# A change to a kernel

A Trainium2 kernel in raw Bass. Each change is traced through the code before it is run; then its result is given, and at the end why.

## The inputs

The reference program's inputs, by name, type and shape:

~~~text
x: float32 [8, 128, 512]
ctx_4096: float32 [8, 128, 512]
mask_BxSxS2_ff0: float32 [8, 128, 128]
L0_attn_w1: float32 [512, 512]
L0_attn_w2: float32 [512, 512]
L0_attn_b2: float32 [512]
L0_attn_sparse_mask: float32 [512, 512]
L0_xattn_wq: float32 [512, 4096]
L0_xattn_wk: float32 [512, 1024]
L0_xattn_wv: float32 [512, 1024]
L0_xattn_wo: float32 [4096, 512]
L0_ffn_w1q: float32 [1376, 128]
L0_ffn_a1: float32 [2, 512]
L0_ffn_b1: float32 [1376, 2]
L0_ffn_w3q: float32 [1376, 128]
L0_ffn_a3: float32 [2, 512]
L0_ffn_b3: float32 [1376, 2]
L0_ffn_w2q: float32 [512, 344]
L0_ffn_a2: float32 [2, 1376]
L0_ffn_b2: float32 [512, 2]
~~~

## The kernel

This version passes the check below. Parts that the changes do not touch are left out, as marked.

~~~python
from contextlib import ExitStack
import numpy as np
import concourse.bass as bass
from concourse import mybir
F32 = mybir.dt.float32
F32R = mybir.dt.float32r
ALU = mybir.AluOpType
ACT = mybir.ActivationFunctionType
AX = mybir.AxisListType
P = 128
B, S, D = 8, 128, 512
KC = D // P
TOK = B * S
HALF = TOK // 2
QH, KV, DK = 32, 8, 128
HG = QH // KV
FF = 1376
FQ = FF // 4
FT = (FQ + P - 1) // P
EPS = 1e-5
RANK = 2
LORA_SCALE = 0.5
STK = 96
LOWEST = -3.4e38
SLOTS = KV * B
TE = HG + 1
CH_A, CH_CTX = 8, 8
CH0 = CH_A + CH_CTX
CH_PAIR, CH_EVEN = 20, 11
NCH = CH0 + KV // 2 * CH_PAIR
WK, WQ = 0, 1
WV = WQ + HG
RING = 4
LAG = 3
FIRST, BODY = 2, 16
TURNS = 3
SPLIT_AT = [[[0], [1], [2], [3], [4, 5], [6, 7], [8], [9, 10]],
            [[0], [1], [2], [3], [4], [5], [6], [7, 8]]]
def first_chunk(g):
    return CH0 + CH_PAIR * (g // 2) + CH_EVEN * (g % 2)
def place_of(c):
    p, i = (c - CH0) // CH_PAIR, (c - CH0) % CH_PAIR
    g, i = (2 * p, i) if i < CH_EVEN else (2 * p + 1, i - CH_EVEN)
    if i < WV:
        return g, ("k", 0) if i == WK else ("q", i - WQ)
    if g % 2 == 0 and i < WV + 2:
        return g, ("v", i - WV)
    return g, ("o", i - WV - 2 * (g % 2 == 0))
def tiles_of(n):
    if n == -1:
        return list(range(TE)) + [TE, TE + 1]
    half = {3: (n + 5) // 4, 0: (n + 4) // 4, 1: (n + 3) // 4, 2: (n + 2) // 4}[n % 4]
    if half >= 2 * KV:
        return []
    return [TE * half + e for e in {3: [0, 1], 0: [2], 1: [3], 2: [4]}[n % 4]]
def chunks_of(n):
    if n >= SLOTS - B:
        return []
    g = n // B + 1
    return [first_chunk(g) + i for i in SPLIT_AT[g % 2][n % B]]
def decoder_block(nc, stream, x, mask, consts, spmask, b2, w1q, w3q, w2q, a_cols, bg_rows, bu_rows,
                  a2_cols, b2_rows, out):
    with ExitStack() as ctx:
        def sem(name):
            return ctx.enter_context(nc.semaphore(name))
        def sb(scope, name, shape, dt=F32):
            return scope.enter_context(nc.sbuf_tensor(name, shape, dt))
        ps = ctx.enter_context(nc.psum_tensor("ps", [P, 8, 512], F32))
# ... lines 69 to 158 left out
        g2_raw = sb(r3, "g2_raw", [P, FT, D])
        bd_raw = sb(r3, "bd_raw", [STK, D])
        gs_h = sb(r3, "gs_h", [P, FT, HALF], F32R)
        v_s = sb(r3, "v_s", [STK, HALF], F32R)
        g2_h = sb(r3, "g2_h", [P, FT, D], F32R)
        bd_s = sb(r3, "bd_s", [STK, D], F32R)
# ... lines 165 to 167 left out
        gsum = sb(r3, "gsum", [P, FT, HALF])
        lacc0 = sb(r3, "lacc0", [P, RANK + 1, HALF])
        sil = sb(r3, "sil", [P, 2, HALF])
        gate = sb(r3, "gate", [P, 2, HALF])
        prod = sb(r3, "prod", [P, HALF])
        g2_l = sb(r3, "g2_l", [P, FT, D], F32R)
# ... lines 174 to 176 left out
        lacc1 = sb(r3, "lacc1", [P, RANK + 1, HALF])
        lacc = [lacc0, lacc1]
# ... lines 179 to 199 left out
        womm, accd = sem("womm"), sem("accd")
        in_ff = [sem(f"in_ff{i}") for i in range(4)]
        a_hi, a_lo, g_hi, g_lo = sem("a_hi"), sem("a_lo"), sem("g_hi"), sem("g_lo")
        bs_hi, bg_lod, bu_lod = sem("bs_hi"), sem("bg_lod"), sem("bu_lod")
        g2_hi, g2_lo = sem("g2_hi"), sem("g2_lo")
        bd_hi, bd_lo, seld = sem("bd_hi"), sem("bd_lo"), sem("seld")
        t3, t3_hi, t3_lo, xsum = sem("t3"), sem("t3_hi"), sem("t3_lo"), sem("xsum")
        xs_hid, xs_lod = sem("xs_hid"), sem("xs_lod")
        umm, u_hid, u_lod = sem("umm"), sem("u_hid"), sem("u_lod")
        gu, sild, gated, gsd, gs_hid, gs_lod = (sem("gu"), sem("sild"), sem("gated"), sem("gsd"),
                                                sem("gs_hid"), sem("gs_lod"))
        l_dve, prodd, l_pool, l_sum = sem("l_dve"), sem("prodd"), sem("l_pool"), sem("l_sum")
        l_hid, l_lod, vm, v3_hi, v3_lo = (sem("l_hid"), sem("l_lod"), sem("vm"), sem("v3_hi"),
                                          sem("v3_lo"))
        down, outd, stored = sem("down"), sem("outd"), [sem(f"stored{i}") for i in range(4)]
        def three(pe, dst, a_hi, a_lo, b_hi, b_lo, first, last):
            pe.matmul(dst, a_hi, b_hi, start=first, stop=False)
            pe.matmul(dst, a_hi, b_lo, start=False, stop=False)
            return pe.matmul(dst, a_lo, b_hi, start=False, stop=last)
        def f(ap):
            return ap.bitcast(F32)
        def at(value, per_turn, turn):
            return value if turn is None else turn * per_turn + value
        def chunk_dst(c):
            if c < CH_A:
                return (w2_h, w2_l)[0][:, c // 2] if c % 2 else w1_h[:, c // 2], \
                    w2_l[:, c // 2] if c % 2 else w1_l[:, c // 2]
            if c < CH0:
                k, hf = (c - CH_A) // 2, (c - CH_A) % 2
# ... lines 229 to 233 left out
            if kind == "o":
                return wo_h[:, g % 2, i, :], wo_l[:, g % 2, i, :]
            pair = (wk_h[:], wk_l[:]) if kind == "k" else (wq_h[:, i], wq_l[:, i])
            return tuple(p.rearrange("p k c -> p (k c)") for p in pair)
        def chunk_src(c):
            src = stg[:, c % RING, :]
            if c >= CH0 and place_of(c)[1][0] == "v":
                return src.rearrange("p (k c) -> p k c", k=KC)
            return src
        def values_of(n):
            b = n % B
            return (vo_h[:, b, :], vo_l[:, b, :]) if n // B % 2 else (ve_h[:, b % 2, :], ve_l[:, b % 2, :])
        def makes_values(n):
            return n < SLOTS and n // B % 2 == 0
        def value_count(n):
            return B * (n // (2 * B)) + (n % B + 1 if n // B % 2 == 0 else B)
        turns_a = [(1, 0), (1, 1)]
        for b in range(B + LAG):
            turns_a += [(1, b + 2)] * (b + 2 < B) + [(2, b - LAG)] * (b >= LAG)
        place_a = {t: i for i, t in enumerate(turns_a)}
        early_tiles = {B - 1: [0], B: [1, 2], B + 1: [3, 4], B + 2: [5, 6]}
        PRE = 4
        def early_chunks(b):
            rest = CH0 + CH_EVEN - CH_A - PRE
            return range(CH_A + PRE + rest * b // (B + LAG), CH_A + PRE + rest * (b + 1) // (B + LAG))
        UPS = FT * 4
        TAIL = SLOTS - B + 2
        LATE = TAIL + 1
        t3_bank = [7, 2, 7, 2, 7, 7, 7, 7]
        down_bank = [4, 5, 7, 4, 5, 7, 4, 0]
        def up_of(i):
            t = i % UPS // 4
            return i // UPS, t, i % 4, min(P, FQ - t * P)
        loop_slots = range(FIRST, FIRST + BODY)
        tail_slots = range(FIRST + BODY * TURNS, SLOTS + 2)
        TPT, CPT, VPT = TE * BODY // 4, CH_PAIR, B
        block = ctx.enter_context(nc.Block())
        @block.sync
        def _(sp):
            def load_chunk(c, turn=None, src=None):
                if c >= RING:
                    if c - RING < CH_A:
                        sp.wait_ge(wlo, c - RING + 1)
                    else:
                        sp.wait_ge(chunk_lo, at(c - RING - CH_A + 1, RING, turn))
                sp.dma_start(stg[:, c % RING, :], stream[c] if src is None else src)\
                  .then_inc(in_stg[c % RING], 16)
            for c in range(RING):
                load_chunk(c)
            sp.dma_start(cst[:], consts).then_inc(in_cst, 16)
            for b in range(2):
                sp.dma_start(xres[:, b, :], x[b]).then_inc(in_x[b], 16)
# ... lines 286 to 300 left out
            sp.wait_ge(tile_mm, TE * 2 * KV)
            sp.wait_ge(vmm, SLOTS // 2)
            sp.wait_ge(chunk_lo, NCH - CH_A)
            sp.dma_start(a_raw[:], a_cols.rearrange("(k p) c -> p k c", p=P)).then_inc(in_ff[0], 16)
            sp.dma_start(g1_raw[:], w1q).then_inc(in_ff[0], 16)
            sp.dma_start(g3_raw[:], w3q).then_inc(in_ff[0], 16)
            sp.dma_start(bg_raw[:], bg_rows).then_inc(in_ff[1], 16)
            sp.dma_start(bu_raw[:], bu_rows).then_inc(in_ff[1], 16)
            sp.dma_start(a2c[:], a2_cols).then_inc(in_ff[3], 16)
            sp.wait_ge(womm, SLOTS - B)
            sp.dma_start(g2_raw[:, 0:FT - 1, :], w2q[0:(FT - 1) * P].rearrange("(t p) n -> p t n", p=P))\
              .then_inc(in_ff[2], 16)
            sp.dma_start(g2_raw[0:FQ - (FT - 1) * P, FT - 1, :], w2q[(FT - 1) * P:FQ]).then_inc(in_ff[2], 16)
            sp.dma_start(bd_raw[:], b2_rows).then_inc(in_ff[2], 16)
            for b in range(B):
                sp.wait_ge(outd, b + 1)
# ... lines 317 to 320 left out
        def _(pe):
# ... lines 322 to 330 left out
            def transpose_a(norm, b):
                i = place_a[norm, b]
                pe.wait_ge(xnd, i + 1)
                if i >= 2:
                    pe.wait_ge(tr_lo, i - 1)
                for k in range(KC):
                    mm = pe.transpose(ps[:, 4 + i % 2, k * P:(k + 1) * P],
                                      xn[:, i % 2, k * P:(k + 1) * P], ident)
                mm.then_inc(tr, 1)
# ... lines 340 to 382 left out
            def transpose_c(b):
                pe.wait_ge(xnd, len(turns_a) + b + 1)
                last = b if b > 4 else b - 1
                if last > 0:
                    pe.wait_ge(xsum, last)
                for k in range(KC):
                    mm = pe.transpose(ps[:, t3_bank[b], k * P:(k + 1) * P],
                                      xn3[:, b % 2, k * P:(k + 1) * P], ident)
                mm.then_inc(t3, 1)
            def slot(n, turn=None):
                b, g = n % B, n // B
                if n < SLOTS:
# ... lines 395 to 413 left out
                if n >= 2:
# ... lines 415 to 419 left out
                    for h in range(HG):
                        cols = slice(h * P, (h + 1) * P)
                        mm = three(pe, ps[:, 6, :], o_h[:, cols], o_l[:, cols],
                                   wo_h[:, (m // B) % 2, h, :], wo_l[:, (m // B) % 2, h, :],
                                   h == 0, h == HG - 1)
                    mm.then_inc(womm, 1)
                if makes_values(n):
                    pe.wait_ge(chunk_lo, at(first_chunk(g) + WV + 2 - CH_A, CPT, turn))
# ... lines 428 to 442 left out
            def lora_in(hf):
                pe.wait_ge(a_lo, 1)
                pe.wait_ge(t3_lo, 4 * hf + 4)
                for k in range(KC):
                    mm = three(pe, ps[0:STK, 3 + hf, :], a_h[:, k, :], a_l[:, k, :],
                               xc_h[:, k, :], xc_l[:, k, :], k == 0, k == KC - 1)
                mm.then_inc(umm, 1)
            def up(i):
                hf, t, j, rows = up_of(i)
                cols = slice(j * FQ + t * P, j * FQ + t * P + rows)
                toks = slice(hf * HALF, (hf + 1) * HALF)
                if i == 0:
                    pe.wait_ge(g_lo, 4)
                if i % UPS == 0:
                    pe.wait_ge(xs_lod, hf + 1)
                if i >= 2:
                    pe.wait_ge(gated, i - 1)
                halves = ((0, g1_h, g1_l, bg_s, bg_lod), (1, g3_h, g3_l, bu_s, bu_lod))
                for s, w_h, w_l, _, _ in halves:
                    three(pe, ps[0:rows, 2 * s + i % 2, :], w_h[:, cols], w_l[:, cols], xs_h[:, toks],
                          xs_l[:, toks], True, False)
                if i % UPS == 0:
                    pe.wait_ge(u_lod, hf + 1)
                for s, _, _, rows_s, parts in halves:
                    if i == 0:
                        pe.wait_ge(parts, 1)
                    mm = pe.matmul(ps[0:rows, 2 * s + i % 2, :], rows_s[:, cols], u_s[:, toks],
                                   start=False, stop=True)
                mm.then_inc(gu, 1)
            def lora_out(hf):
                pe.wait_ge(seld, 1)
                pe.wait_ge(l_lod, hf + 1)
                if hf == 1:
                    pe.wait_ge(v3_lo, 1)
                for r in range(RANK):
                    pe.matmul(ps[0:STK, 6, :], sel[:, r, :], lo_h[:, r, :], start=(r == 0), stop=False)
                    mm = pe.matmul(ps[0:STK, 6, :], sel[:, r, :], lo_l[:, r, :], start=False,
                                   stop=(r == RANK - 1))
                mm.then_inc(vm, 1)
            def down_rows(b, t):
                if t == 0:
                    if b == 0:
                        pe.wait_ge(g2_lo, 1)
                    if 3 <= b < B - 1:
                        pe.wait_ge(outd, b - 2)
                    if b == B - 1:
                        pe.wait_ge(gated, 2 * UPS - 1)
                pe.wait_ge(gs_lod, FT * (b // 4) + t + 1)
                rows = min(P, FQ - t * P)
                cols = slice((b % 4) * S, (b % 4 + 1) * S)
                three(pe, ps[:, down_bank[b], :], gs_h[0:rows, t, cols], gs_l[0:rows, t, cols],
                      g2_h[0:rows, t, :], g2_l[0:rows, t, :], t == 0, False)
            def down_lora(b):
                pe.wait_ge(bd_lo, 1)
                pe.wait_ge(v3_lo, b // 4 + 1)
                cols = slice((b % 4) * S, (b % 4 + 1) * S)
                pe.matmul(ps[:, down_bank[b], :], v_s[:, cols], bd_s[:], start=False, stop=True)\
                  .then_inc(down, 1)
            for n in range(FIRST):
# ... lines 502 to 504 left out
                    slot(n, turn)
            for n in tail_slots:
                slot(n)
                if n == SLOTS:
                    lora_in(0)
            up(0)
            up(1)
            transpose_c(B - 3)
            for i in range(2, UPS):
                up(i)
                if i == 3:
                    transpose_c(B - 2)
                if i == 5:
                    transpose_c(B - 1)
                if i == 7:
                    lora_in(1)
            for i in range(UPS, 2 * UPS):
                up(i)
                if i == UPS + 2:
                    lora_out(0)
                if i == UPS + 3:
                    for b in range(4):
                        for t in range(FT):
                            down_rows(b, t)
                        down_lora(b)
            for t in range(FT):
                for b in range(4, B):
                    down_rows(b, t)
            lora_out(1)
            for b in range(4, B):
                down_lora(b)
        @block.scalar
        def _(act):
            def chunk(c, turn=None):
                act.wait_ge(in_stg[c % RING], at(16 * (c // RING + 1), 16 * CPT // RING, turn))
                if c >= CH0:
                    g, (kind, i) = place_of(c)
                    if kind in "kq" and g >= 1:
                        e = 0 if kind == "k" else 1 + i
                        act.wait_ge(tile_mm, at(TE * (2 * g - 1) + e + 1, TPT, turn))
                    elif kind == "v" and g >= 2:
                        act.wait_ge(vmm, at(B * (g // 2), VPT, turn))
                    elif kind == "o" and g >= 2:
                        act.wait_ge(womm, at(B * (g - 1), BODY, turn))
                    elif kind == "o":
                        act.wait_ge(wprod, KC)
                act.copy(chunk_dst(c)[0], chunk_src(c)).then_inc(chunk_hi, 1)
            for c in range(CH_A):
                chunk(c)
            act.wait_ge(in_cst, 16)
            act.copy(ones[:], ones_raw).then_inc(ones_d, 1)
            act.wait_ge(in_b2, 16)
            act.wait_ge(ones_d, 1)
            act.copy(b2_s[:], b2_raw[:]).then_inc(b2_hi, 1)
            for m in range(KC):
                act.wait_ge(attd, m + 1)
                act.copy(at_h[:, m, :], atf[:, m, :]).then_inc(at_hid, 1)
            def split_a(norm, b):
                i = place_a[norm, b]
                act.wait_ge(tr, i + 1)
                act.copy(xT_h[:, :, b * S:(b + 1) * S],
                         ps[:, 4 + i % 2, :].rearrange("p (k t) -> p k t", k=KC)).then_inc(tr_hi, 1)
            split_a(1, 0)
# ... lines 568 to 582 left out
            def split_q(n, turn):
                act.wait_ge(rope_add, at(TE * (n // 4) + TE, TPT, turn))
                if n >= 1:
                    act.wait_ge(scored, at(n, BODY, turn))
                act.copy(qs_h[:], qr[:, (n // 4) % 2, :, (n % 4) * P:(n % 4 + 1) * P]).then_inc(q_hi, 1)
            def split_c(b):
                act.wait_ge(t3, b + 1)
                if b >= 4:
                    act.wait_ge(umm, 1)
                act.copy(xc_h[:, :, (b % 4) * S:(b % 4 + 1) * S],
                         ps[:, t3_bank[b], :].rearrange("p (k t) -> p k t", k=KC)).then_inc(t3_hi, 1)
            def split_p(m, turn):
                act.wait_ge(pT, at(m + 1, BODY, turn))
                if m >= 1:
                    act.wait_ge(pv, at(m, BODY, turn))
                act.copy(pT_h[:], ps[:, 4, :]).then_inc(pT_hid, 1)
            def slot(n, turn=None):
                if n >= 2:
                    m = n - 2
                    act.wait_ge(pv, at(m + 1, BODY, turn))
                    if m >= 1:
                        act.wait_ge(womm, at(m, BODY, turn))
                    act.copy(o_h[:], ps[:, 5, :]).then_inc(o_hid, 1)
                if TAIL + 3 <= n <= SLOTS:
                    split_c(n - TAIL - 3)
                if n + 1 < SLOTS:
                    split_q(n + 1, turn)
                if LATE <= n <= SLOTS:
                    split_p(n - 1, turn)
                if n < SLOTS:
                    act.wait_ge(maxed, at(n + 1, BODY, turn))
                    for h in range(HG):
# ... lines 615 to 622 left out
                if makes_values(n):
                    act.wait_ge(vmm, at(value_count(n), VPT, turn))
                    if n >= 2:
                        act.wait_ge(pv, at(n - 1, BODY, turn))
                    act.copy(values_of(n)[0], ps[:, 7, 0:P])
                    act.copy(values_of(n + B)[0], ps[:, 7, P:2 * P]).then_inc(v_hid, 1)
            def weights_hi(n):
                if n == TAIL + 2:
                    act.wait_ge(in_ff[0], 3 * 16)
                    act.copy(a_h[:], a_raw[:]).then_inc(a_hi, 1)
                    act.copy(g1_h[:], g1_raw[:]).then_inc(g_hi, 1)
                if n == TAIL + 3:
                    act.copy(g3_h[:], g3_raw[:]).then_inc(g_hi, 1)
                if n == TAIL + 4:
                    act.wait_ge(in_ff[1], 2 * 16)
                    act.copy(bg_s[:], bg_raw[:]).then_inc(bs_hi, 1)
                if n == TAIL + 5:
                    act.copy(bu_s[:], bu_raw[:]).then_inc(bs_hi, 1)
            def split_sum(hf):
                cols = slice(hf * HALF, (hf + 1) * HALF)
                act.wait_ge(xsum, 4 * hf + 4)
                act.copy(xs_h[:, cols], xs_f[:]).then_inc(xs_hid, 1)
                act.wait_ge(umm, hf + 1)
                act.mul(u_s[:, cols], ps[0:STK, 3 + hf, :], LORA_SCALE).then_inc(u_hid, 1)
            def silu(i):
                hf, t, j, rows = up_of(i)
                act.wait_ge(gu, i + 1)
                if i >= 2:
                    act.wait_ge(gated, i - 1)
                act.activation(sil[0:rows, i % 2, :], ps[0:rows, i % 2, :], ACT.Silu).then_inc(sild, 1)
            def weigh(i):
                hf, t, j, rows = up_of(i)
                act.wait_ge(gated, i + 1)
                if i % UPS == 1:
                    dst = lacc[hf][0:rows, RANK, :]
                else:
                    if i >= 5:
                        act.wait_ge(l_pool, i // 2 - 1 - hf)
                    dst = prod[0:rows, :]
                act.activation(dst, gate[0:rows, i % 2, :], ACT.Copy, scale=a2c[0:rows, t * 4 + j, 1:2])\
                   .then_inc(prodd, 1)
            def split_gs(hf, t):
                rows = min(P, FQ - t * P)
                act.wait_ge(gsd, (hf * FT + t + 1) * 3)
                if hf == 1:
                    act.wait_ge(down, 4)
                elif t == 0:
                    act.wait_ge(womm, SLOTS)
                act.copy(gs_h[0:rows, t, :], gsum[0:rows, t, :]).then_inc(gs_hid, 1)
            def split_lora(hf):
                act.wait_ge(l_sum, hf + 1)
                if hf == 1:
                    act.wait_ge(vm, 1)
                act.copy(lo_h[:], lacc[hf][:, 0:RANK, :]).then_inc(l_hid, 1)
            def split_v(hf):
                act.wait_ge(vm, hf + 1)
                if hf == 1:
                    act.wait_ge(down, 4)
                act.mul(v_s[:], ps[0:STK, 6, :], LORA_SCALE).then_inc(v3_hi, 1)
            split_q(0, None)
            for n in range(FIRST):
                slot(n)
            with act.Fori(0, TURNS) as turn:
                for n in loop_slots:
                    slot(n, turn)
            for n in tail_slots:
                slot(n)
                weights_hi(n)
            split_sum(0)
            split_c(4)
            act.wait_ge(in_ff[3], 16)
            for i in range(2 * UPS):
                silu(i)
                if i % 2 and i < 2 * UPS - 1:
                    weigh(i)
                if i == 1:
                    split_c(5)
                if i == 3:
                    split_c(6)
                if i == 5:
                    split_c(7)
                    act.wait_ge(womm, SLOTS)
                    act.wait_ge(in_ff[2], 3 * 16)
                    act.copy(g2_h[:, 0:FT - 1, :], g2_raw[:, 0:FT - 1, :])
                    act.copy(g2_h[0:FQ - (FT - 1) * P, FT - 1, :], g2_raw[0:FQ - (FT - 1) * P, FT - 1, :])\
                       .then_inc(g2_hi, 1)
                if i == 7:
                    split_sum(1)
                    act.copy(bd_s[:], bd_raw[:]).then_inc(bd_hi, 1)
                    act.copy(sel[:], sel_raw.rearrange("p (r c) -> p r c", r=RANK)).then_inc(seld, 1)
                if i % 4 == 0 and i:
                    split_gs((i // 4 - 1) // FT, (i // 4 - 1) % FT)
                if i == UPS + 1:
                    split_lora(0)
                if i == UPS + 3:
                    split_v(0)
            split_gs(1, FT - 1)
            split_lora(1)
            split_v(1)
        @block.vector
        def _(dve):
            def norm_stats(norm, b):
                i = norm * B + b
                if i >= 2:
                    dve.wait_ge(agg, i - 1)
                dve.bn_stats(stats[:, i % 2, :], xres[:, b, :]).then_inc(bns, 1)
                dve.wait_ge(bns, i + 1)
                dve.bn_aggr(mv[:, norm, b, :], stats[:, i % 2, :]).then_inc(agg, 1)
                dve.wait_ge(agg, i + 1)
                dve.tensor_scalar(vep[:, norm, b:b + 1], mv[:, norm, b, 1:2], EPS, None, ALU.add)\
                   .then_inc(vepd, 1)
            def apply_norm(dst, norm, b):
                return dve.tensor_scalar(dst, xres[:, b, :], mv[:, norm, b, 0:1],
                                         rstd[:, norm, b:b + 1], ALU.subtract, ALU.mult)
            def norm_a(norm, b):
                i = place_a[norm, b]
                dve.wait_ge(powd, b // 2 + 1 if norm == 1 else B // 2 + b + 1)
                if i >= 2:
                    dve.wait_ge(tr, i - 1)
                apply_norm(xn[:, i % 2, :], norm - 1, b).then_inc(xnd, 1)
            def split_a(norm, b):
                i = place_a[norm, b]
                cols = slice(b * S, (b + 1) * S)
                dve.wait_ge(tr_hi, i + 1)
                dve.tensor_tensor(xT_l[:, :, cols], ps[:, 4 + i % 2, :].rearrange("p (k t) -> p k t", k=KC),
                                  f(xT_h[:, :, cols]), ALU.subtract).then_inc(tr_lo, 1)
            for c in range(CH_A):
                dve.wait_ge(chunk_hi, c + 1)
                hi, lo = chunk_dst(c)
                dve.tensor_tensor(lo, stg[:, c % RING, :], f(hi), ALU.subtract).then_inc(wlo, 1)
                if c in (3, 4):
                    dve.wait_ge(in_x[c - 3], 16)
# ... lines 755 to 760 left out
            dve.wait_ge(b2_hi, 1)
            dve.tensor_tensor(b2_s[32:64, :], b2_raw[32:64, :], f(b2_s[32:64, :]), ALU.subtract)\
               .then_inc(b2_lo, 1)
            dve.wait_ge(in_spm, 16)
            for m in range(KC):
                dve.wait_ge(wprod, m + 1)
                dve.tensor_tensor(atf[:, m, :], ps[:, m, :], spm[:, m, :], ALU.mult).then_inc(attd, 1)
            for m in range(KC):
                dve.wait_ge(at_hid, m + 1)
                dve.tensor_tensor(at_l[:, m, :], atf[:, m, :], f(at_h[:, m, :]), ALU.subtract)\
                   .then_inc(at_lod, 1)
                if m == 1:
# ... lines 773 to 775 left out
            def rope(t, turn):
# ... lines 777 to 785 left out
                def table(lo, hi, tab):
                    return tab[lo:hi, :].rearrange("p (a s) -> p a s", a=1).to_broadcast([hi - lo, 4, S])
                dve.tensor_tensor(qr[:, half % 2, e, :].rearrange("p (b s) -> p b s", b=4), src,
                                  table(0, DK, cosT), ALU.mult)
                dve.tensor_tensor(dst[0:h], src[h:DK], table(h, DK, sinT), ALU.mult)
                dve.tensor_tensor(dst[h:DK], src[0:h], table(0, h, sinT), ALU.mult).then_inc(rope_mul, 1)
            for b in range(B + LAG):
                if b >= LAG:
# ... lines 794 to 813 left out
            def split_sum(hf):
                cols = slice(hf * HALF, (hf + 1) * HALF)
                dve.wait_ge(xs_hid, hf + 1)
                dve.tensor_tensor(xs_l[:, cols], xs_f[:], f(xs_h[:, cols]), ALU.subtract)\
                   .then_inc(xs_lod, 1)
                dve.wait_ge(u_hid, hf + 1)
                dve.scalar_tensor_tensor(out=u_s[32:64, cols], in0=ps[32:64, 3 + hf, :], scalar=LORA_SCALE,
                                         in1=f(u_s[32:64, cols]), op0=ALU.mult, op1=ALU.subtract)\
                   .then_inc(u_lod, 1)
            def split_p(m, turn):
                dve.wait_ge(pT_hid, at(m + 1, BODY, turn))
                dve.tensor_tensor(pT_l[:], ps[:, 4, :], f(pT_h[:]), ALU.subtract).then_inc(pT_lod, 1)
            def split_c(b):
                cols = slice((b % 4) * S, (b % 4 + 1) * S)
                dve.wait_ge(t3_hi, b + 1)
                dve.tensor_tensor(xc_l[:, :, cols], ps[:, t3_bank[b], :].rearrange("p (k t) -> p k t", k=KC),
                                  f(xc_h[:, :, cols]), ALU.subtract).then_inc(t3_lo, 1)
                if b == 4:
                    dve.wait_ge(xs_lod, 1)
                dve.tensor_reduce(xs_f[:, cols], ps[:, t3_bank[b], :].rearrange("p (k t) -> p t k", k=KC),
                                  AX.X, ALU.add).then_inc(xsum, 1)
            def slot(n, turn=None):
                b = n % B
                if n >= 2:
                    dve.wait_ge(o_hid, at(n - 1, BODY, turn))
                if n < SLOTS:
                    if n >= 2:
                        dve.wait_ge(pT, at(n - 1, BODY, turn))
                    dve.wait_ge(scored, at(n + 1, BODY, turn))
                if n >= 2:
                    dve.tensor_tensor(o_l[:], ps[:, 5, :], f(o_h[:]), ALU.subtract).then_inc(o_lod, 1)
                if n < SLOTS:
                    for h in range(HG):
                        last = dve.tensor_tensor_reduce(pr[:, n % 2, h, :], ps[:, n % 2, h * P:(h + 1) * P],
# ... lines 848 to 850 left out
                    dve.wait_ge(masked, at(n + 1, BODY, turn))
                    dve.tensor_scalar(nmx[:, n % 2, :], mx[:, n % 2, :], -1.0, None, ALU.mult)\
                       .then_inc(maxed, 1)
                if n == SLOTS + 1:
                    split_sum(0)
                if LATE <= n <= SLOTS:
                    split_p(n - 1, turn)
                if n >= TAIL + 3:
                    split_c(n - TAIL - 3)
                if n < SLOTS:
                    dve.wait_ge(expd, at(n + 1, BODY, turn))
                    if n >= 2:
# ... lines 863 to 868 left out
                if n >= 2:
                    m = n - 2
                    dve.wait_ge(womm, at(m + 1, BODY, turn))
                    if m >= B:
                        dve.wait_ge(accd, at(m - B + 1, BODY, turn))
# ... lines 874 to 877 left out
                        norm_stats(2, n - TAIL)
                if makes_values(n):
                    dve.wait_ge(v_hid, at(value_count(n), VPT, turn))
                    for i in range(2):
                        hi, lo = values_of(n + B * i)
                        last = dve.tensor_tensor(lo, ps[:, 7, i * P:(i + 1) * P], f(hi), ALU.subtract)
                    last.then_inc(v_lod, 1)
            def norm_c(b):
                dve.wait_ge(powd, B // 2 + B + 1 + b)
                if b >= 2:
                    dve.wait_ge(t3, b - 1)
                elif b == 0:
                    dve.wait_ge(tile_mm, TE * 2 * KV)
                apply_norm(xn3[:, b % 2, :], 2, b).then_inc(xnd, 1)
            def stack_lo(stk, raw, src, count, done):
                dve.wait_ge(src, count)
                dve.tensor_tensor(stk[64:STK, :], raw[64:STK, :], f(stk[64:STK, :]), ALU.subtract)\
                   .then_inc(done, 1)
            def gate_up(i):
                hf, t, j, rows = up_of(i)
                dst = gsum[0:rows, t, :] if j == 0 else gate[0:rows, i % 2, :]
                dve.wait_ge(sild, i + 1)
                if j == 0 and hf == 1:
                    dve.wait_ge(gs_lod, t + 1)
                if j and i >= 3:
                    dve.wait_ge(gsd, 3 * (i // 4) + max(j - 2, 0))
                    if j % 2:
                        dve.wait_ge(prodd, i // 2)
                dve.tensor_tensor(dst, ps[0:rows, 2 + i % 2, :], sil[0:rows, i % 2, :], ALU.mult)\
                   .then_inc(gated, 1)
                dve.wait_ge(gated, i + 1)
                for r in range(RANK):
                    if r == 1 and i % 2 and i < 2 * UPS - 1:
                        continue
                    c = a2c[0:rows, t * 4 + j, r:r + 1]
                    if i % UPS == 0:
                        dve.tensor_scalar(lacc[hf][:, r, :], dst, c, None, ALU.mult).then_inc(l_dve, 1)
                    else:
                        dve.wait_ge(l_dve, 3 * (i // 2) + (0 if r == 0 else -1) + (i % 2) * (1 + r))
                        dve.scalar_tensor_tensor(out=lacc[hf][0:rows, r, :], in0=dst, scalar=c,
                                                 in1=lacc[hf][0:rows, r, :], op0=ALU.mult, op1=ALU.add)\
                           .then_inc(l_dve, 1)
            def split_gs(hf, t):
                rows = min(P, FQ - t * P)
                dve.wait_ge(gs_hid, hf * FT + t + 1)
                dve.tensor_tensor(gs_l[0:rows, t, :], gsum[0:rows, t, :], f(gs_h[0:rows, t, :]),
                                  ALU.subtract).then_inc(gs_lod, 1)
            def sum_lora(hf):
                dve.wait_ge(l_dve, (hf + 1) * UPS * 3 // 2 + hf)
                dve.wait_ge(l_pool, (hf + 1) * (UPS // 2 - 1) - hf)
                dve.tensor_tensor(lacc[hf][:, 1, :], lacc[hf][:, 1, :], lacc[hf][:, RANK, :], ALU.add)\
                   .then_inc(l_sum, 1)
            def split_lora(hf):
                dve.wait_ge(l_hid, hf + 1)
                dve.tensor_tensor(lo_l[:], lacc[hf][:, 0:RANK, :], f(lo_h[:]), ALU.subtract)\
                   .then_inc(l_lod, 1)
            def split_v(hf):
                dve.wait_ge(v3_hi, hf + 1)
                dve.scalar_tensor_tensor(out=v_s[32:64, :], in0=ps[32:64, 6, :], scalar=LORA_SCALE,
                                         in1=f(v_s[32:64, :]), op0=ALU.mult, op1=ALU.subtract)\
                   .then_inc(v3_lo, 1)
            def add_out(b):
                dve.wait_ge(down, b + 1)
                if b >= 4:
                    dve.wait_ge(stored[b % 4], 16)
                dve.tensor_tensor(ost[:, b % 4, :], ps[:, down_bank[b], :], xres[:, b, :], ALU.add)\
                   .then_inc(outd, 1)
            dve.wait_ge(in_mask, 16)
            for n in range(FIRST):
                slot(n)
            with dve.Fori(0, TURNS) as turn:
                for n in loop_slots:
                    slot(n, turn)
            for n in tail_slots:
                slot(n)
                if n >= TAIL + 1:
                    norm_c(n - TAIL - 1)
                if n == TAIL + 3:
                    dve.wait_ge(a_hi, 1)
                    dve.tensor_tensor(a_l[:], a_raw[:], f(a_h[:]), ALU.subtract).then_inc(a_lo, 1)
                if n == SLOTS + 1:
                    stack_lo(bu_s, bu_raw, bs_hi, 2, bu_lod)
            dve.wait_ge(in_ff[3], 16)
            for i in range(2 * UPS):
                if i % 4 == 1 and i > 1:
                    split_gs((i // 4 - 1) // FT, (i // 4 - 1) % FT)
                gate_up(i)
                if i == 0:
                    norm_c(B - 1)
                if i == 1:
                    split_c(5)
                if i == 3:
                    split_c(6)
                if i == 5:
                    split_c(7)
                if i == 7:
                    split_sum(1)
                    stack_lo(bd_s, bd_raw, bd_hi, 1, bd_lo)
                if i == UPS:
                    sum_lora(0)
                if i == UPS + 1:
                    split_lora(0)
                if i == UPS + 3:
                    split_v(0)
                    for b in range(4):
                        add_out(b)
            sum_lora(1)
            split_gs(1, FT - 1)
            split_lora(1)
            split_v(1)
            for b in range(4, B):
                add_out(b)
        @block.gpsimd
        def _(pool):
            def chunk(c, turn=None):
                pool.wait_ge(chunk_hi, at(c + 1, CPT, turn))
                hi, lo = chunk_dst(c)
                pool.tensor_tensor(lo, chunk_src(c), f(hi), ALU.subtract).then_inc(chunk_lo, 1)
            pool.wait_ge(in_cst, 16)
            def inverse_a(i):
                pool.wait_ge(vepd, 2 * i + 2)
                pool.tensor_tensor(rstd[:, 0, 2 * i:2 * i + 2], vep[:, 0, 2 * i:2 * i + 2],
                                   minus_half[:, 0:2], ALU.pow).then_inc(powd, 1)
            def add_rope(t, turn):
                half, e = t // TE, t % TE
                pool.wait_ge(rope_mul, at(t + 1, TPT, turn))
                pool.tensor_tensor(qr[:, half % 2, e, :], qr[:, half % 2, e, :], rot[:, t % 2, :], ALU.add)\
                    .then_inc(rope_add, 1)
            def split_q(n, turn):
                pool.wait_ge(q_hi, at(n + 1, BODY, turn))
                pool.tensor_tensor(qs_l[:], qr[:, (n // 4) % 2, :, (n % 4) * P:(n % 4 + 1) * P],
                                   f(qs_h[:]), ALU.subtract).then_inc(q_lo, 1)
            inverse_a(0)
            inverse_a(1)
            for c in range(CH_A, CH_A + PRE):
                chunk(c)
            for b in range(B + LAG):
# ... lines 1015 to 1026 left out
                for t in early_tiles.get(b, []):
                    add_rope(t, None)
                    if t == TE - 1:
                        split_q(0, None)
            def slot(n, turn=None):
                if n + 1 < SLOTS:
                    split_q(n + 1, turn)
                if n < SLOTS:
                    pool.wait_ge(recd, at(n + 1, BODY, turn))
                    pool.tensor_tensor(pr[:, n % 2], pr[:, n % 2],
                                       rc[:, n % 2, :].rearrange("p (h a) -> p h a", a=1)
                                       .to_broadcast([P, HG, P]), ALU.mult).then_inc(normd, 1)
                for c in chunks_of(n):
                    chunk(c, turn)
                for t in tiles_of(n):
                    add_rope(t, turn)
# ... lines 1043 to 1047 left out
            def inverse_c(b):
                pool.wait_ge(vepd, 2 * B + b + 1)
                pool.tensor_tensor(rstd[:, 2, b:b + 1], vep[:, 2, b:b + 1], minus_half[:, 0:1], ALU.pow)\
                    .then_inc(powd, 1)
            for n in tail_slots:
                slot(n)
                if TAIL + 3 <= n <= SLOTS:
                    i, piece = divmod(n - TAIL - 3, 2)
                    hi, lo, raw = ((g1_h, g1_l, g1_raw), (g3_h, g3_l, g3_raw))[i]
                    cols = slice(piece * FF // 2, (piece + 1) * FF // 2)
                    pool.wait_ge(g_hi, i + 1)
                    pool.tensor_tensor(lo[:, cols], raw[:, cols], f(hi[:, cols]), ALU.subtract)\
                        .then_inc(g_lo, 1)
                if n >= TAIL:
                    inverse_c(n - TAIL)
                if n == SLOTS:
                    pool.wait_ge(powd, B // 2 + 2 * B - 1)
                    pool.wait_ge(bs_hi, 1)
                    pool.tensor_tensor(bg_s[64:STK, :], bg_raw[64:STK, :], f(bg_s[64:STK, :]), ALU.subtract)\
                        .then_inc(bg_lod, 1)
                    pool.wait_ge(bg_lod, 1)
            for i in range(2 * UPS):
                hf, t, j, rows = up_of(i)
                if j:
                    pool.wait_ge(gated, i + 1)
                    if i > 1:
                        pool.wait_ge(gsd, 3 * (i // 4) + j - 1)
                    pool.tensor_tensor(gsum[0:rows, t, :], gsum[0:rows, t, :], gate[0:rows, i % 2, :],
                                       ALU.add).then_inc(gsd, 1)
                if i % 2 and i % UPS != 1 and i < 2 * UPS - 1:
                    pool.wait_ge(prodd, (i + 1) // 2)
                    if i > 3:
                        pool.wait_ge(l_pool, i // 2 - 1 - hf)
                    pool.tensor_tensor(lacc[hf][0:rows, RANK, :], lacc[hf][0:rows, RANK, :], prod[0:rows, :],
                                       ALU.add).then_inc(l_pool, 1)
                if i == 4:
                    r = FQ - (FT - 1) * P
                    pool.wait_ge(g2_hi, 1)
                    pool.tensor_tensor(g2_l[:, 0:FT - 1, :], g2_raw[:, 0:FT - 1, :],
                                       f(g2_h[:, 0:FT - 1, :]), ALU.subtract)
                    pool.tensor_tensor(g2_l[0:r, FT - 1, :], g2_raw[0:r, FT - 1, :],
                                       f(g2_h[0:r, FT - 1, :]), ALU.subtract).then_inc(g2_lo, 1)
def _rope_tables():
    inv = 1.0 / 10000.0 ** (np.arange(0, DK, 2, dtype=np.float32) / np.float32(DK))
    ang = np.arange(S, dtype=np.float32)[None, :] * inv.astype(np.float32)[:, None]
    share = np.float64(DK) ** -0.25
    c, s = np.cos(ang.astype(np.float32)) * share, np.sin(ang.astype(np.float32)) * share
    return np.concatenate([c, c]).astype(np.float32), np.concatenate([s, -s]).astype(np.float32)
def _stack(rows, at_row):
    st = np.zeros((STK, rows.shape[1]), rows.dtype)
    for g in range(3):
        st[32 * g + at_row:32 * g + at_row + RANK] = rows
    return st
def kernel(x, ctx_4096, mask_BxSxS2_ff0, L0_attn_w1, L0_attn_w2, L0_attn_b2, L0_attn_sparse_mask,
           L0_xattn_wq, L0_xattn_wk, L0_xattn_wv, L0_xattn_wo, L0_ffn_w1q, L0_ffn_a1, L0_ffn_b1,
           L0_ffn_w3q, L0_ffn_a3, L0_ffn_b3, L0_ffn_w2q, L0_ffn_a2, L0_ffn_b2):
    import concourse.bacc as _bacc
    from concourse.bass_utils import run_bass_kernel_spmd as _run
    a = np.asarray
    f32 = a(x).dtype
# ... lines 1108 to 1113 left out
        for hf in range(2):
            stream[CH_A + 2 * k + hf] = ctxT[k * P:(k + 1) * P, hf * HALF:(hf + 1) * HALF]
    def heads(w):
        w = a(w)
        return w.reshape(KC, P, -1, P).transpose(2, 1, 0, 3).reshape(-1, P, KC * P)
# ... lines 1119 to 1135 left out
    for g in range(3):
        a_cols[:, 32 * g + RANK:32 * g + 2 * RANK] = a3[:, 32 * g + RANK:32 * g + 2 * RANK]
    a2 = a(L0_ffn_a2).reshape(RANK, 4, FQ)
    a2_cols = np.zeros((P, FT, 4, RANK), f32)
    for t in range(FT):
        rows = min(P, FQ - t * P)
        a2_cols[:rows, t] = a2[:, :, t * P:t * P + rows].transpose(2, 1, 0)
    arrays = {
# ... lines 1144 to 1151 left out
    for name, v in arrays.items():
        v = np.ascontiguousarray(v)
        given[f"in_{name}"] = v
        args.append(nc.dram_tensor(f"in_{name}", v.shape, mybir.dt.from_np(v.dtype), kind="ExternalInput").ap())
    args.append(nc.dram_tensor("out", (B, S, D), F32, kind="ExternalOutput").ap())
# ... lines 1157 to 1160 left out
~~~

## The check

Each version is built for the chip and then run in the instruction-level simulator with its race detector on. The run must end, and the outputs must be finite and agree with the reference within bounds. A version can fail by a data race, a semaphore race, a deadlock, NaN or inf, wrong values, a read of memory that it has not written, or a refusal by the build. The simulator fills memory that was never written with NaN and refuses most reads of bytes that still belong to an earlier tile.

## Change 1, to the kernel above

~~~diff
--- before.py
+++ after.py
@@ -264,6 +264,8 @@
         def up_of(i):
             t = i % UPS // 4
             return i // UPS, t, i % 4, min(P, FQ - t * P)
+        def weighed(i):
+            return 3 * (i // 2) + 2 + i % 2
         loop_slots = range(FIRST, FIRST + BODY)
         tail_slots = range(FIRST + BODY * TURNS, SLOTS + 2)
         TPT, CPT, VPT = TE * BODY // 4, CH_PAIR, B
@@ -520,9 +522,9 @@
                     lora_in(1)
             for i in range(UPS, 2 * UPS):
                 up(i)
-                if i == UPS + 2:
+                if i == UPS + 3:
                     lora_out(0)
-                if i == UPS + 3:
+                if i == UPS + 4:
                     for b in range(4):
                         for t in range(FT):
                             down_rows(b, t)
@@ -638,6 +640,13 @@
                     act.copy(bg_s[:], bg_raw[:]).then_inc(bs_hi, 1)
                 if n == TAIL + 5:
                     act.copy(bu_s[:], bu_raw[:]).then_inc(bs_hi, 1)
+                if n == SLOTS:
+                    act.wait_ge(womm, SLOTS - B)
+                    act.wait_ge(in_ff[2], 3 * 16)
+                    act.copy(bd_s[:], bd_raw[:]).then_inc(bd_hi, 1)
+                    act.copy(g2_h[:, 0:FT - 1, :], g2_raw[:, 0:FT - 1, :])
+                    act.copy(g2_h[0:FQ - (FT - 1) * P, FT - 1, :], g2_raw[0:FQ - (FT - 1) * P, FT - 1, :])\
+                       .then_inc(g2_hi, 1)
             def split_sum(hf):
                 cols = slice(hf * HALF, (hf + 1) * HALF)
                 act.wait_ge(xsum, 4 * hf + 4)
@@ -701,21 +710,15 @@
                     split_c(6)
                 if i == 5:
                     split_c(7)
-                    act.wait_ge(womm, SLOTS)
-                    act.wait_ge(in_ff[2], 3 * 16)
-                    act.copy(g2_h[:, 0:FT - 1, :], g2_raw[:, 0:FT - 1, :])
-                    act.copy(g2_h[0:FQ - (FT - 1) * P, FT - 1, :], g2_raw[0:FQ - (FT - 1) * P, FT - 1, :])\
-                       .then_inc(g2_hi, 1)
                 if i == 7:
                     split_sum(1)
-                    act.copy(bd_s[:], bd_raw[:]).then_inc(bd_hi, 1)
                     act.copy(sel[:], sel_raw.rearrange("p (r c) -> p r c", r=RANK)).then_inc(seld, 1)
+                if i == UPS + 1:
+                    split_lora(0)
+                if i == UPS + 4:
+                    split_v(0)
                 if i % 4 == 0 and i:
                     split_gs((i // 4 - 1) // FT, (i // 4 - 1) % FT)
-                if i == UPS + 1:
-                    split_lora(0)
-                if i == UPS + 3:
-                    split_v(0)
             split_gs(1, FT - 1)
             split_lora(1)
             split_v(1)
@@ -893,28 +896,35 @@
                 dve.wait_ge(src, count)
                 dve.tensor_tensor(stk[64:STK, :], raw[64:STK, :], f(stk[64:STK, :]), ALU.subtract)\
                    .then_inc(done, 1)
+            def gated_tile(i):
+                hf, t, j, rows = up_of(i)
+                return gsum[0:rows, t, :] if j == 0 else gate[0:rows, i % 2, :]
             def gate_up(i):
                 hf, t, j, rows = up_of(i)
-                dst = gsum[0:rows, t, :] if j == 0 else gate[0:rows, i % 2, :]
                 dve.wait_ge(sild, i + 1)
                 if j == 0 and hf == 1:
                     dve.wait_ge(gs_lod, t + 1)
+                if i >= 3:
+                    dve.wait_ge(l_dve, weighed(i - 2))
                 if j and i >= 3:
                     dve.wait_ge(gsd, 3 * (i // 4) + max(j - 2, 0))
                     if j % 2:
                         dve.wait_ge(prodd, i // 2)
-                dve.tensor_tensor(dst, ps[0:rows, 2 + i % 2, :], sil[0:rows, i % 2, :], ALU.mult)\
+                dve.tensor_tensor(gated_tile(i), ps[0:rows, 2 + i % 2, :], sil[0:rows, i % 2, :], ALU.mult)\
                    .then_inc(gated, 1)
+            def weigh(i):
+                hf, t, j, rows = up_of(i)
                 dve.wait_ge(gated, i + 1)
                 for r in range(RANK):
                     if r == 1 and i % 2 and i < 2 * UPS - 1:
                         continue
                     c = a2c[0:rows, t * 4 + j, r:r + 1]
                     if i % UPS == 0:
-                        dve.tensor_scalar(lacc[hf][:, r, :], dst, c, None, ALU.mult).then_inc(l_dve, 1)
+                        dve.tensor_scalar(lacc[hf][:, r, :], gated_tile(i), c, None, ALU.mult)\
+                           .then_inc(l_dve, 1)
                     else:
                         dve.wait_ge(l_dve, 3 * (i // 2) + (0 if r == 0 else -1) + (i % 2) * (1 + r))
-                        dve.scalar_tensor_tensor(out=lacc[hf][0:rows, r, :], in0=dst, scalar=c,
+                        dve.scalar_tensor_tensor(out=lacc[hf][0:rows, r, :], in0=gated_tile(i), scalar=c,
                                                  in1=lacc[hf][0:rows, r, :], op0=ALU.mult, op1=ALU.add)\
                            .then_inc(l_dve, 1)
             def split_gs(hf, t):
@@ -957,11 +967,14 @@
                     dve.tensor_tensor(a_l[:], a_raw[:], f(a_h[:]), ALU.subtract).then_inc(a_lo, 1)
                 if n == SLOTS + 1:
                     stack_lo(bu_s, bu_raw, bs_hi, 2, bu_lod)
+                    stack_lo(bd_s, bd_raw, bd_hi, 1, bd_lo)
             dve.wait_ge(in_ff[3], 16)
             for i in range(2 * UPS):
+                gate_up(i)
+                if i:
+                    weigh(i - 1)
                 if i % 4 == 1 and i > 1:
                     split_gs((i // 4 - 1) // FT, (i // 4 - 1) % FT)
-                gate_up(i)
                 if i == 0:
                     norm_c(B - 1)
                 if i == 1:
@@ -972,15 +985,15 @@
                     split_c(7)
                 if i == 7:
                     split_sum(1)
-                    stack_lo(bd_s, bd_raw, bd_hi, 1, bd_lo)
                 if i == UPS:
                     sum_lora(0)
                 if i == UPS + 1:
                     split_lora(0)
-                if i == UPS + 3:
+                if i == UPS + 4:
                     split_v(0)
                     for b in range(4):
                         add_out(b)
+            weigh(2 * UPS - 1)
             sum_lora(1)
             split_gs(1, FT - 1)
             split_lora(1)
@@ -1066,8 +1079,17 @@
                     pool.tensor_tensor(bg_s[64:STK, :], bg_raw[64:STK, :], f(bg_s[64:STK, :]), ALU.subtract)\
                         .then_inc(bg_lod, 1)
                     pool.wait_ge(bg_lod, 1)
+            pool.wait_ge(womm, SLOTS)
+            pool.wait_ge(g2_hi, 1)
+            pool.tensor_tensor(g2_l[:, 0:FT - 1, :], g2_raw[:, 0:FT - 1, :],
+                               f(g2_h[:, 0:FT - 1, :]), ALU.subtract)
+            r = FQ - (FT - 1) * P
+            pool.tensor_tensor(g2_l[0:r, FT - 1, :], g2_raw[0:r, FT - 1, :],
+                               f(g2_h[0:r, FT - 1, :]), ALU.subtract).then_inc(g2_lo, 1)
             for i in range(2 * UPS):
                 hf, t, j, rows = up_of(i)
+                if j == 1:
+                    pool.wait_ge(l_dve, weighed(i - 1))
                 if j:
                     pool.wait_ge(gated, i + 1)
                     if i > 1:
@@ -1080,13 +1102,6 @@
                         pool.wait_ge(l_pool, i // 2 - 1 - hf)
                     pool.tensor_tensor(lacc[hf][0:rows, RANK, :], lacc[hf][0:rows, RANK, :], prod[0:rows, :],
                                        ALU.add).then_inc(l_pool, 1)
-                if i == 4:
-                    r = FQ - (FT - 1) * P
-                    pool.wait_ge(g2_hi, 1)
-                    pool.tensor_tensor(g2_l[:, 0:FT - 1, :], g2_raw[:, 0:FT - 1, :],
-                                       f(g2_h[:, 0:FT - 1, :]), ALU.subtract)
-                    pool.tensor_tensor(g2_l[0:r, FT - 1, :], g2_raw[0:r, FT - 1, :],
-                                       f(g2_h[0:r, FT - 1, :]), ALU.subtract).then_inc(g2_lo, 1)
 def _rope_tables():
     inv = 1.0 / 10000.0 ** (np.arange(0, DK, 2, dtype=np.float32) / np.float32(DK))
     ang = np.arange(S, dtype=np.float32)[None, :] * inv.astype(np.float32)[:, None]
~~~

### Trace

1. The diff in order.
- `weighed(i)` is added: a count on `l_dve`.
- PE: `lora_out(0)` moves from UPS+2 to UPS+3 (bank 6, `vm`). The first four down products move from UPS+3 to UPS+4 (banks 4, 5, 7, 4).
- Scalar `weights_hi`: the `bd_s` and `g2_h` copies move to n == SLOTS, behind `womm` SLOTS - B and `in_ff[2]` 48.
- Scalar loop: the old copies go, with their wait for `womm` SLOTS. `split_lora(0)` and `split_v(0)` now precede `split_gs`, and `split_v` moves to UPS+4.
- Vector: `gate_up` is cut into `gate_up` and `weigh`. `weigh(i-1)` follows `gate_up(i)`, and `split_gs` comes after both. A `l_dve` wait is added.
- Vector: `stack_lo(bd_s...)` moves to n == SLOTS+1. `split_v(0)` and `add_out` move to UPS+4, and `weigh(23)` follows the loop.
- Pool: `g2_l` is made before the loop behind `womm` SLOTS and `g2_hi`. A `l_dve` wait is added at j == 1, and the block at i == 4 goes.

2. Constants: FQ = 344, FT = 3, UPS = 12, SLOTS = 64, TAIL = 58. Rows are 128, 128, 88 for t = 0, 1, 2. The loop runs i = 0..23.

3. Does `weighed` count correctly? Even i does r = 0 and 1, two increments. Odd i below 23 does one, because of `continue`. After weigh(0) the count is 2, after weigh(1) 3, after weigh(2) 5, after weigh(11) 18, after weigh(22) 35, after weigh(23) 37. The formula gives weighed(0) = 2, weighed(1) = 3, weighed(11) = 15+2+1 = 18, weighed(22) = 35. These agree, and sum_lora's waits of 18 and 36+1 = 37 match.

4. Can `gate_up(i)` overwrite a tile that `weigh` still needs? `gate_up(3)` writes gate[1], read by weigh(1), and waits for 3, which weigh(1), issued in trip 2, supplies. `gate_up(14)` writes gate[0] and waits weighed(12) = 20, issued in trip 13. `gate_up(23)` waits weighed(21) = 33, issued in trip 22. Scalar reads of gate[1] are covered by `prodd` i//2: at i = 23 that is 11, from the odd trips 1..21. Pool reads are covered by `gsd`: i = 6 waits 3, i = 7 waits 4.

5. Can the pool alter gsum before weigh(0) reads it? At i = 1 the pool waits `l_dve` 2, both increments of weigh(0). At i = 13 it waits weighed(12) = 20, both of weigh(12). The reader is protected, and weigh(0) is issued in trip 1 without waiting on the pool, so no cycle arises there.

6. Does the new order at UPS stop anything? Trip 12: sum_lora(0) needs `l_dve` 18, supplied by weigh(11) just before it, and `l_pool` 5 from the pool's i = 3, 5, 7, 9, 11. Trip 13: Vector split_gs(0,2) waits `gs_hid` 3, which Scalar gives at i = 12. `split_lora(0)` on Scalar waits `l_sum` 1, already due from trip 12.

7. PE at i = 15 runs lora_out(0) with `l_lod` 1, then up(16), then the down rows. Scalar at 16 runs silu(16), split_v(0) (`vm` 1), then split_gs(1,0), which waits `down` 4. Vector at 16 runs gate_up(16), weigh(15), split_v(0), add_out. `down` needs `v3_lo` 1, which depends on Scalar's split_v, now placed ahead of split_gs. The chain ends, and `outd` 1 for b = 3 comes from add_out(0).

8. Is gsum safe in the second half? gate_up(12), (16), (20) wait `gs_lod` 1, 2, 3, issued in trips 5, 9, 13. All precede their waits.

9. Early weights: SP starts the `in_ff[2]` loads after `womm` 56, which PE reaches without Scalar's n == 64 copies, so the new Scalar waits end. `bd_hi` 1 is issued at Scalar n = 64 and read by Vector at n = 65. `g2_hi` reaches the pool before its loop. PE's waits for `g2_lo` and `bd_lo` remain.

10. Is the weaker `womm` 56 enough for the bytes below `g2_h` and `bd_s`? g2_raw 6144 + bd_raw 2048 = 8192 bytes, loaded by SP at the same 56. gs_h 6144 + v_s 2048 = 8192, written after 64. g2_h + bd_s are the next 8192. One half of `wo_h` or `wo_l` is HG × 512 × 4 = 8192 bytes, and the half of even groups is free at 56. The allocation lines that would prove this overlay, and what lies below `g2_l`, are left out, so nothing is claimed from them. `g2_l` does keep a wait for 64.

11. Now the waits inside `weigh`, `3 * (i // 2) + (0 if r == 0 else -1) + (i % 2) * (1 + r)`. Each accumulation reads what an earlier one wrote to the same row of lacc.
- i = 2, r = 0: waits 3; last writer weigh(1) r = 0 is increment 3. Exact.
- i = 2, r = 1: waits 2; last writer weigh(0) r = 1 is increment 2. Exact.
- i = 14, r = 1: waits 20; writer weigh(12) r = 1 is 20. Exact.
- i = 21, r = 0: waits 31; writer weigh(20) r = 0 is 31. Exact.
- i = 23, r = 0: waits 34; writer weigh(22) r = 0 is 34. Exact.
- i = 23, r = 1: waits 33 - 1 + 2 = 34; writer weigh(22) r = 1 is 35. One short.

12. What covered that short count before the change? The old queue was: increments 34 and 35 of trip 22, then the gate_up(23) multiply with `gated` 24, then `dve.wait_ge(gated, i + 1)`, that is 24, then the two accumulations of trip 23. VectorE's queue is strict FIFO per the Trainium skill's PSUM page, and the wait was on an operation behind increment 35. So 35 was finished when trip 23 accumulated.

13. And now? The queue is gate_up(23) with `gated` 24, weigh(22) r = 0 (34), weigh(22) r = 1 (35). Trip 23 has no split_gs (23 % 4 = 3) and no other call. After the loop, weigh(23) waits `gated` 24, whose producer precedes 34 and 35 and proves nothing about them. Then r = 0 waits 34 and issues as increment 36; r = 1 waits 34 and issues. No wait demands 35 or 36. The r = 1 operation reads and writes `lacc[1][0:88, 1, :]`, which increment 35 writes in the same 88 rows.

14. Does being on one engine order them? The Trainium skill's VectorE page says that the DRAIN does not make a same-engine read-after-write safe and that a semaphore is needed. It measured one intervening DVE operation to remove the stale read on the chip, and increment 36 does intervene, so silicon might give right numbers. A detector that derives order from waits has no edge from 35 to the last accumulation.

15. Weighing: the handoffs, counts and turn order close elsewhere, apart from overlays in left-out lines. The definite gap is weigh(23), r = 1, against weigh(22), r = 1, on every schedule. The forecast is a data race on `lacc1`, with some chance that the detector accepts the intervening operation as ordering.

Verdict before the run: it fails with a data race (chance of passing: 17 in 100).

### Result

The version failed with a data race.

~~~text
RaceCondition: Single-core race (core 0)
READ(lacc1) without proper synchronization with prior op WRITE(lacc1) which is DVE instruction #1359, but this READ is only synchronized with DVE instructions through #1358.
Prior Instruction I-5601 : DVE TensorScalarPtr wait:S[l_dve]>=32 out=[dt.float32@lacc1_set+512:[[1536, 88], [1, 512]]] in=[dt.float32@gate_set:[[1024, 88], [1, 512]], dt.float32@a2c_set+21:[[24, 88], [1, 1]], dt.float32@lacc1_set+512:[[1536, 88], [1, 512]]] op0=AluOpType.mult reverse0=False op1=AluOpType.add reverse1=False apply_transpose=False is_tensor_scalar_addr=False is_scalar_tensor_tensor=True is_tensor_tensor_scan=False negate_second_output=False  update:S[l_dve]++1
Current Instruction I-5606 : DVE TensorScalarPtr wait:S[l_dve]>=34 out=[dt.float32@lacc1_set+512:[[1536, 88], [1, 512]]] in=[dt.float32@gate_set+512:[[1024, 88], [1, 512]], dt.float32@a2c_set+23:[[24, 88], [1, 1]], dt.float32@lacc1_set+512:[[1536, 88], [1, 512]]] op0=AluOpType.mult reverse0=False op1=AluOpType.add reverse1=False apply_transpose=False is_tensor_scalar_addr=False is_scalar_tensor_tensor=True is_tensor_tensor_scan=False negate_second_output=False  update:S[l_dve]++1
Prior Instruction Traceback:
  File
~~~

## Trying a fix

Step 11 found this short count and step 13 its exposure. The message's prior write, with wait 32, is `weigh(22)`, r = 1, increment 35 of `l_dve`, DVE #1359; the current read, with wait 34, is `weigh(23)`, r = 1, ordered only through #1358. It must wait for 35.

~~~diff
--- before.py
+++ after.py
@@ -924,5 +924,5 @@
                            .then_inc(l_dve, 1)
                     else:
-                        dve.wait_ge(l_dve, 3 * (i // 2) + (0 if r == 0 else -1) + (i % 2) * (1 + r))
+                        dve.wait_ge(l_dve, 3 * (i // 2) + (0 if r == 0 else -1) + (i % 2) * (1 + 2 * r))
                         dve.scalar_tensor_tensor(out=lacc[hf][0:rows, r, :], in0=gated_tile(i), scalar=c,
                                                  in1=lacc[hf][0:rows, r, :], op0=ALU.mult, op1=ALU.add)\
~~~

The new term changes only odd i with r = 1, which is issued for i = 23 alone: 33 - 1 + 3 = 35. Increment 35 comes from `weigh(22)`, issued earlier on the same queue, so the wait ends and orders the accumulation behind the write. Even trips and r = 0 keep their counts, and the final total stays 37. What remains is a fault hidden in the closing sums, splits or down products, whose printed waits appear to close. Chance of passing: 90 in 100.

The patched version passed the check.

The patched version passed, so the printed weighing, closing sums and early weights all pass the check together; it was not run on a chip. The patch cures the fault: the last accumulation now waits for increment 35, the write that it reads, and still not for 36. No other wait value changes, and no part of the change is given up. The printed code shows no other short count in `weigh`.

## Why change 1 failed

A read of bytes that an earlier compute operation of the same engine wrote needs a wait that covers that write, such as one that counts it or a later compute operation on the same in-order queue, or one for another engine's work issued behind such a wait, or else an explicit drain. The checker takes an intervening operation that no wait counts as no order. Before the change `dve.wait_ge(gated, i + 1)` gave that order, because the multiply of i = 23 stood behind both accumulations of i = 22.

The rule comes from the message; the Trainium skill's VectorE page agrees that a same-engine read-after-write needs a semaphore. That page also measured one intervening DVE operation as removing the stale read. The r = 0 accumulation intervenes, so likely only the checker objects; this exact pair on a chip is not run.

The trace in hindsight. The forecast was right. Step 11 decided it: "waits 33 - 1 + 2 = 34; writer weigh(22) r = 1 is 35. One short." Steps 12 and 13 found the lost cover. The message confirms the exposure of step 13, and the pass of the version before the change agrees with step 12. Step 10 rested on left-out allocation lines and said so. The failed run settles the doubt in steps 14 and 15: this detector does not accept the intervening operation as order. As the patched version changes only this wait and passes, the early-weight overlays of step 10 also pass the check.

To carry over. When an operation that signals one semaphore is moved ahead of other work on the same VectorE queue, recount each later wait that its signal silently backed up by covering that work, above all in the last trip where a special case alters the increments.
